# Re-peeling of the batch loop on all engines, one shared semaphore for the DRAM writes, and lighter synchronisation in the FFN tail

A Trainium2 kernel in raw Bass, reviewed for correctness before it was run.

## The reference

~~~python
import numpy as np
import jax
import jax.numpy as jnp
def _softmax(x, axis=-1):
    return jax.nn.softmax(x, axis=axis)
def _gelu(x):
    return jax.nn.gelu(x, approximate=True)
def _silu(x):
    return jax.nn.silu(x)
def _sigmoid(x):
    return jax.nn.sigmoid(x)
def _layernorm(x, axis=-1, eps=1e-05):
    m = jnp.mean(x, axis=axis, keepdims=True)
    v = jnp.var(x, axis=axis, keepdims=True)
    return (x - m) / jnp.sqrt(v + eps)
def _scatter_add(tgt, idx, src, axis=0):
    return tgt.at[idx].add(src)
def _segment_sum(src, seg, n):
    return jax.ops.segment_sum(src, seg, n)
kernel_name = 'mk_adaln_d1_jaxref_r8_48aafe'
def setup_inputs(seed: int=0):
    np.random.seed(seed)
    _w = jnp.asarray
    def _L0_attn_setup():
        import jax, jax.numpy as jnp
        import numpy as np
        D_MODEL = 128
        NUM_HEADS = 16
        HEAD_DIM = D_MODEL // NUM_HEADS
        key = jax.random.key(seed)
        ks = jax.random.split(key, 5)
        B, S = (1, 512)
        scale = 0.02
        return {'x': jax.random.normal(ks[0], (B, S, D_MODEL), dtype=jnp.float32), 'w_q': jax.random.normal(ks[1], (D_MODEL, D_MODEL), dtype=jnp.float32) * scale, 'w_k': jax.random.normal(ks[2], (D_MODEL, D_MODEL), dtype=jnp.float32) * scale, 'w_v': jax.random.normal(ks[3], (D_MODEL, D_MODEL), dtype=jnp.float32) * scale, 'w_o': jax.random.normal(ks[4], (D_MODEL, D_MODEL), dtype=jnp.float32) * scale}
    _L0_attn_in = _L0_attn_setup()
    def _L0_ffn_setup():
        import jax, jax.numpy as jnp
        import numpy as np
        E = 8
        TOP_K = 2
        ROUTE_SCALE = 1.0
        ALPHA = 1.702
        LIMIT = 7.0
        D = 128
        F = 128
        B, S = (2, 128)
        def swiglu(h):
            g = jnp.minimum(h[..., ::2], LIMIT)
            l = jnp.clip(h[..., 1::2], -LIMIT, LIMIT)
            return g * jax.nn.sigmoid(ALPHA * g) * (l + 1.0)
        if __name__ == '__main__':
            out = reference(**setup_inputs())
            print(out.shape, out.dtype)
        key = jax.random.key(seed)
        ks = jax.random.split(key, 16)
        sd = 1.0 / np.sqrt(D)
        sf = 1.0 / np.sqrt(F)
        return {'x': jax.random.normal(ks[0], (B, S, D), jnp.float32), 'gate_w': jax.random.normal(ks[1], (E, D), jnp.float32) * sd, 'gate_b': jax.random.normal(ks[2], (E,), jnp.float32) * 0.01, 'w1': jax.random.normal(ks[3], (E, 2 * F, D), jnp.float32) * sd, 'b1': jax.random.normal(ks[4], (E, 2 * F), jnp.float32) * 0.01, 'w3': jax.random.normal(ks[5], (E, 2 * F, D), jnp.float32) * sd, 'b3': jax.random.normal(ks[6], (E, 2 * F), jnp.float32) * 0.01, 'w2': jax.random.normal(ks[7], (E, D, F), jnp.float32) * sf, 'b2': jax.random.normal(ks[8], (E, D), jnp.float32) * 0.01, 'sw1': jax.random.normal(ks[9], (2 * F, D), jnp.float32) * sd, 'sb1': jax.random.normal(ks[10], (2 * F,), jnp.float32) * 0.01, 'sw3': jax.random.normal(ks[11], (2 * F, D), jnp.float32) * sd, 'sb3': jax.random.normal(ks[12], (2 * F,), jnp.float32) * 0.01, 'sw2': jax.random.normal(ks[13], (D, F), jnp.float32) * sf, 'sb2': jax.random.normal(ks[14], (D,), jnp.float32) * 0.01}
    _L0_ffn_in = _L0_ffn_setup()
    _L0_c = _w((lambda *s: np.random.randn(*s).astype(np.float32) * 0.05)(8, 128))
    _L0_wmod = _w((lambda *s: np.random.randn(*s).astype(np.float32) * 0.05)(128, 6 * 128) * 128 ** (-0.5))
    _d = {'L0_attn_x': _L0_attn_in['x'], 'L0_attn_w_q': _L0_attn_in['w_q'], 'L0_attn_w_k': _L0_attn_in['w_k'], 'L0_attn_w_v': _L0_attn_in['w_v'], 'L0_attn_w_o': _L0_attn_in['w_o'], 'L0_ffn_gate_w': _L0_ffn_in['gate_w'], 'L0_ffn_gate_b': _L0_ffn_in['gate_b'], 'L0_ffn_w1': _L0_ffn_in['w1'], 'L0_ffn_b1': _L0_ffn_in['b1'], 'L0_ffn_w3': _L0_ffn_in['w3'], 'L0_ffn_b3': _L0_ffn_in['b3'], 'L0_ffn_w2': _L0_ffn_in['w2'], 'L0_ffn_b2': _L0_ffn_in['b2'], 'L0_ffn_sw1': _L0_ffn_in['sw1'], 'L0_ffn_sb1': _L0_ffn_in['sb1'], 'L0_ffn_sw3': _L0_ffn_in['sw3'], 'L0_ffn_sb3': _L0_ffn_in['sb3'], 'L0_ffn_sw2': _L0_ffn_in['sw2'], 'L0_ffn_sb2': _L0_ffn_in['sb2'], 'L0_c': _L0_c, 'L0_wmod': _L0_wmod}
    _x0 = _d['L0_attn_x']
    _d['L0_attn_x'] = jax.random.normal(jax.random.fold_in(jax.random.key(seed), 1), (8, 256, 128), dtype=_x0.dtype)
    del _x0
    return _d
def reference(L0_attn_x, L0_attn_w_q, L0_attn_w_k, L0_attn_w_v, L0_attn_w_o, L0_ffn_gate_w, L0_ffn_gate_b, L0_ffn_w1, L0_ffn_b1, L0_ffn_w3, L0_ffn_b3, L0_ffn_w2, L0_ffn_b2, L0_ffn_sw1, L0_ffn_sb1, L0_ffn_sw3, L0_ffn_sb3, L0_ffn_sw2, L0_ffn_sb2, L0_c, L0_wmod):
    def _L0_attn_ref(x, w_q, w_k, w_v, w_o):
        import jax, jax.numpy as jnp
        import numpy as np
        D_MODEL = 128
        NUM_HEADS = 16
        HEAD_DIM = D_MODEL // NUM_HEADS
        B, S, _ = x.shape
        q = x @ w_q.T
        k = x @ w_k.T
        v = x @ w_v.T
        q = q.reshape(B, S, NUM_HEADS, HEAD_DIM)
        k = k.reshape(B, S, NUM_HEADS, HEAD_DIM)
        v = v.reshape(B, S, NUM_HEADS, HEAD_DIM)
        scale = HEAD_DIM ** (-0.5)
        scores = jnp.einsum('bqhd,bkhd->bhqk', q, k) * scale
        weights = jax.nn.softmax(scores, axis=-1)
        out = jnp.einsum('bhqk,bkhd->bqhd', weights, v)
        concat = out.reshape(B, S, D_MODEL)
        return concat @ w_o.T
    def _L0_ffn_ref(x, gate_w, gate_b, w1, b1, w3, b3, w2, b2, sw1, sb1, sw3, sb3, sw2, sb2):
        import jax, jax.numpy as jnp
        import numpy as np
        E = 8
        TOP_K = 2
        ROUTE_SCALE = 1.0
        ALPHA = 1.702
        LIMIT = 7.0
        D = 128
        F = 128
        B, S = (2, 128)
        def swiglu(h):
            g = jnp.minimum(h[..., ::2], LIMIT)
            l = jnp.clip(h[..., 1::2], -LIMIT, LIMIT)
            return g * jax.nn.sigmoid(ALPHA * g) * (l + 1.0)
        if __name__ == '__main__':
            out = reference(**setup_inputs())
            print(out.shape, out.dtype)
        inp_shape = x.shape
        xt = x.reshape(-1, D)
        logits = xt @ gate_w.T
        scores = jax.nn.softmax(logits.astype(jnp.float32), axis=-1)
        biased = scores + gate_b.astype(jnp.float32)
        idx = jax.lax.top_k(biased, TOP_K)[1]
        weights = (jnp.take_along_axis(scores, idx, axis=-1) * ROUTE_SCALE).astype(x.dtype)
        cw = jnp.sum(jax.nn.one_hot(idx, E, dtype=x.dtype) * weights[..., None], axis=1)
        h1 = jnp.einsum('td,efd->etf', xt, w1) + b1[:, None, :]
        h3 = jnp.einsum('td,efd->etf', xt, w3) + b3[:, None, :]
        a = swiglu(h1 * h3)
        y = jnp.einsum('etf,edf->etd', a, w2) + b2[:, None, :]
        routed = jnp.einsum('te,etd->td', cw, y)
        sh = swiglu((xt @ sw1.T + sb1) * (xt @ sw3.T + sb3))
        shared = sh @ sw2.T + sb2
        return (routed + shared).reshape(inp_shape)
    x = L0_attn_x
    mod = (_silu(L0_c) @ L0_wmod).reshape(L0_c.shape[0], 6, 1, -1)
    sa, ca, ga, sb, cb, gb = (mod[:, 0], mod[:, 1], mod[:, 2], mod[:, 3], mod[:, 4], mod[:, 5])
    ga = (2 * (ga >= 0) - 1) * jnp.maximum(jnp.abs(ga), 0.25)
    gb = (2 * (gb >= 0) - 1) * jnp.maximum(jnp.abs(gb), 0.25)
    h = _layernorm(x, axis=-1) * (1 + ca) + sa
    x = x + ga * _L0_attn_ref(h, L0_attn_w_q, L0_attn_w_k, L0_attn_w_v, L0_attn_w_o)
    h = _layernorm(x, axis=-1) * (1 + cb) + sb
    x = x + gb * _L0_ffn_ref(h, L0_ffn_gate_w, L0_ffn_gate_b, L0_ffn_w1, L0_ffn_b1, L0_ffn_w3, L0_ffn_b3, L0_ffn_w2, L0_ffn_b2, L0_ffn_sw1, L0_ffn_sb1, L0_ffn_sw3, L0_ffn_sb3, L0_ffn_sw2, L0_ffn_sb2)
    return x
_drawn_inputs = setup_inputs
def setup_inputs(seed=0):
    import zlib
    import numpy as np
    out = dict(_drawn_inputs(seed))
    spreads = {}
    factors = {'L0_attn_w_q': 8.0,
     'L0_attn_w_k': 8.0,
     'L0_attn_w_v': 8.0,
     'L0_attn_w_o': 8.0,
     'L0_ffn_gate_b': 4.806,
     'L0_ffn_b1': 48.615,
     'L0_ffn_b3': 47.13,
     'L0_ffn_b2': 60.085,
     'L0_ffn_sb1': 8.0,
     'L0_ffn_sb3': 22.643,
     'L0_ffn_sb2': 25.507}
    for name, (base, spread) in spreads.items():
        noise = np.random.default_rng([zlib.crc32(name.encode()), seed]).standard_normal(out[name].shape)
        drawn = base * np.exp(spread * noise) if base else spread * noise
        out[name] = jnp.asarray(drawn.astype(out[name].dtype))
    for name, factor in factors.items():
        out[name] = (out[name] * factor).astype(out[name].dtype)
    return out
~~~

## The kernel before

This version passed the check below.

Parts that the change does not touch are left out, as marked.

~~~python
from contextlib import ExitStack
import concourse.bass as bass
from concourse import mybir
def block_kernel(nc, x_d, w4_d, cT_d, wmod_d, w13_d, w2_d, b13_d, b2_d, sb2_d, gw_d, gb_d, ident_d, cols_d, rev_d, y_d):
    fp32, f32r = mybir.dt.float32, mybir.dt.float32r
    ALU, ACT, AX = mybir.AluOpType, mybir.ActivationFunctionType, mybir.AxisListType
    P = 128
    D = x_d.shape[2]
    NT = x_d.shape[1]
    NB = cT_d.shape[1]
    TB = NT // NB
    S = TB * P
    HD = 8
    H = D // HD
    G = 4
    J = H // G
    SCALE = float(HD) ** -0.5
    EPS = 1e-5
    NE = gw_d.shape[1]
    NX = NE + 1
    CT = 4
    CW = CT * P
    NC = NT // CT
    ALPHA, LIMIT = 1.702, 7.0
    SLOTS = H
    DMA = 16
    cwd = nc.dram_tensor("cw_scratch", (NE, NT * P), fp32, kind="Internal").ap()
    ctx = ExitStack()
    with ctx:
        def sb(name, shape, dt=fp32):
            return ctx.enter_context(nc.sbuf_tensor(name, shape, dt))
        def sem(name):
            return ctx.enter_context(nc.semaphore(name))
# ... lines 34 to 55 left out
        cols = sb("cols", [P, 3 + J])
        rev = sb("rev", [P, NE])
        zcol = sb("zcol", [P, 1])
        xn = sb("xn", [P, TB, D])
# ... lines 60 to 67 left out
        V = [Vb[:, n] for n in range(2)]
        M = sb("M", [P, 2, TB, H])
        mhl = sb("mhl", [8, 2, 2, S], f32r)
        OT = sb("OT", [P, G, S])
# ... lines 72 to 85 left out
        sb2 = sb("sb2", [P, 1])
        gwT = sb("gwT", [P, NE])
        gwh = sb("gwh", [P, NE], f32r)
        gwl = sb("gwl", [P, NE], f32r)
        gbb = sb("gbb", [P, NE])
        NF = 21
        F = sb("F", [P, NF, CW])
        w13 = F[:, 0:NX, :]
        PE_RING = 8
        pt = [F[:, NX + n, :] for n in range(PE_RING)]
        R = 3
        t1g, t1l, pg, pl, X, sg, av = [[F[:, R * k + n, :] for n in range(R)] for k in range(7)]
        cwB = sb("cwB", [P, R, CW])
        H2h = Kx[:, 0, 0:H // 2, :].rearrange("p a b -> p (a b)")
        H2l = Kx[:, 0, H // 2:H, :].rearrange("p a b -> p (a b)")
        gan = F[:, NX + PE_RING:NX + PE_RING + 2, :].rearrange("p a b -> p (a b)")
        wmod = F[:, NX + PE_RING + 2:NX + PE_RING + 4, :].rearrange("p a b -> p (a b)")[:, 0:6 * D]\
            .rearrange("p (a b) -> p a b", a=6)
        cwT = Vb[:].rearrange("p a t h r -> p (a t h r)")
        xn2 = [OT[:, 0:2, :].rearrange("p a b -> p (a b)"), OT[:, 2:4, :].rearrange("p a b -> p (a b)")]
        hf2 = [siluB[:, 0:4, :].rearrange("p a b -> p (a b)"), siluB[:, 4:8, :].rearrange("p a b -> p (a b)")]
        zb = ga_b[:, 0:4, :].rearrange("p a b -> p (a b)")
        yo = ga_b[:, 4:8, :]
        lg = sb("lg", [P, NT, NE])
        sc = sb("sc", [P, NT, NE])
        bi = sb("bi", [P, NT, NE])
        eq = sb("eq", [P, NT, NE])
        oh = [sb(f"oh{n}", [P, NT, NE]) for n in range(2)]
        cw = sb("cw", [P, NT, NE])
        r1 = [sb(f"r1_{n}", [P, NT]) for n in range(7)]
        bank = [ctx.enter_context(nc.psum_tensor(f"bank{n}", [P, 512], fp32)) for n in range(8)]
        S_BANK, ST_BANK, PV_BANK, A_BANK, O_BANK, T_BANK = 0, 2, 4, 5, 6, 7
        Y_BANK, Z_BANK = 6, 7
        x_in = [sem(f"x_in{n}") for n in range(4)]
        names = ("c_in w4_in cst_in w13_in ffn_in "
                 "idle_zero wsplit wrep_done silu_sig silu_done silu_bc mod_mm mod_done ga_mm gb_chain ga_chain "
                 "st1_done mv1_done std_in std_done rstd_done "
                 "xn_ready xnT_done h_ready hl_ready qk_mm hi_ready stage_ready copied "
                 "s_mm max_done mT_done m_split st_mm exp_done v_mm v_ready "
                 "pv_mm ot_ready otr_mm rd_ready cc_ready cT_mm cch_ready ccl_ready o_mm rt_ready x2_ready st2_done "
                 "w13hi w13lo gwsplit mv2_done std2_in std2_done rstd2_done "
                 "xn2_ready x2T_done h2_ready h2l_ready gate_mm route exp_gate cw_done cwT_mm cwT_done cwd_out "
                 "g_mm l_mm t1g_ready t1l_ready pg_ready gm_ready pl_ready lc_ready sg_ready x_ready yx_ready a_ready "
                 "w2_mm y_ready z_ready zT_done yo_ready y_out ga_ready gb_ready cwT_zero").split()
        s = {n: sem(n) for n in names}
        mrow = [sem(f"mrow{n}") for n in range(2)]
        cwB_in = [sem(f"cwB_in{n}") for n in range(R)]
        def at_least(e, name, value):
            if isinstance(value, int) and value <= 0:
                return
            e.wait_ge(s[name] if isinstance(name, str) else name, value)
        block = ctx.enter_context(nc.Block())
        def x_before(c, n):
            return NE * c + (n - R if n >= R else n - R + 1)
        def bodies(e, body):
            body(0, 0)
            with e.Fori(0, (NB - 4) // 2) as i:
                body(2 * i + 1, 1)
                body(2 * i + 2, 0)
            for b in range(NB - 3, NB):
                body(b, b % 2)
        def has(b, stage_of):
            return not isinstance(b, int) or 0 <= b + stage_of < NB
        @block.sync
        def _(e):
            e.dma_start(cT[:], cT_d).then_inc(s["c_in"], DMA)
            q = NT // 4
            for n in range(4):
                e.dma_start(xs[:, n * q:(n + 1) * q, :], x_d[:, n * q:(n + 1) * q, :]).then_inc(x_in[n], DMA)
                if n == 0:
                    e.dma_start(wmod, wmod_d).then_inc(s["c_in"], DMA)
                    e.dma_start(w4[:], w4_d).then_inc(s["w4_in"], DMA)
                    for dst, src in ((ident, ident_d), (cols, cols_d), (rev, rev_d)):
                        e.dma_start(dst[:], src).then_inc(s["cst_in"], DMA)
            e.dma_start(w13, w13_d).then_inc(s["w13_in"], DMA)
            e.dma_start(w2[:], w2_d).then_inc(s["ffn_in"], DMA)
            e.dma_start(b13[:], b13_d).then_inc(s["ffn_in"], DMA)
            at_least(e, "cwT_zero", 1)
            e.dma_start(b2[0:NE, :], b2_d).then_inc(s["ffn_in"], DMA)
            e.dma_start(sb2[:], sb2_d).then_inc(s["ffn_in"], DMA)
            e.dma_start(gwT[:], gw_d).then_inc(s["ffn_in"], DMA)
            e.dma_start(gbb[:], gb_d.partition_broadcast(P)).then_inc(s["ffn_in"], DMA)
            def maxima_rows(b, par, half):
                at_least(e, "m_split", 4 * b + 2 * half + 2)
                for part in range(2):
                    for g2 in range(2):
                        e.dma_start(Qst[par][24 + part:P:32, 2 * half + g2, :].bitcast(fp32),
                                    mhl[J * g2:J * g2 + J, half, part, :].bitcast(fp32)).then_inc(mrow[half], DMA)
            maxima_rows(0, 0, 0)
            def body(b, par):
                maxima_rows(b, par, 1)
                if has(b, 1):
                    maxima_rows(b + 1, 1 - par, 0)
            bodies(e, body)
            at_least(e, "cwT_done", NC)
            e.dma_start(cwd, cwT[0:NE, :]).then_inc(s["cwd_out"], DMA)
            at_least(e, "cwd_out", DMA)
            def chunk(c):
                for n in range(1, NX):
                    r = n % R
                    at_least(e, "x_ready", x_before(c, n))
                    e.dma_start(cwB[:, r, :], cwd[n - 1, bass.ds(c * CW, CW)].partition_broadcast(P))\
                     .then_inc(cwB_in[r], DMA)
            def store(c):
                at_least(e, "yo_ready", c + 1)
                e.dma_start(y_d[:, bass.ds(c * CT, CT), :], yo).then_inc(s["y_out"], DMA)
            chunk(0)
            with e.Fori(1, NC) as c:
                chunk(c)
                store(c - 1)
            store(NC - 1)
            at_least(e, "y_out", NC * DMA)
        @block.gpsimd
        def _(e):
            e.memset(zcol[:], 0.0)
            for n in range(2):
                e.memset(V[n], 0.0).then_inc(s["idle_zero"], 1)
            at_least(e, "idle_zero", 2)
            for n in range(2):
                e.memset(V[n][:, :, :, HD:HD + 1], 1.0).then_inc(s["idle_zero"], 1)
            e.memset(b2[:], 0.0).then_inc(s["cwT_zero"], 1)
            def split_w13(n):
                at_least(e, "w13_in", DMA)
                e.tensor_scalar(w13h[:, n, :], w13[:, n, :], 1.0, 0.0, ALU.mult, ALU.add).then_inc(s["w13hi"], 1)
                at_least(e, "w13hi", n + 1)
                e.tensor_tensor(w13l[:, n, :], w13[:, n, :], w13h[:, n, :].bitcast(fp32), ALU.subtract)\
                 .then_inc(s["w13lo"], 1)
            def copy_group(b, par, g, reuse):
                at_least(e, "stage_ready", 4 * b + (3 if g < 2 else 4))
                if reuse:
                    at_least(e, "st_mm", SLOTS * (b - 2) + J * g + J)
                e.tensor_tensor(Qst[par][:, g, :], stage[:, 0, g, :].bitcast(fp32), zcol[:].to_broadcast([P, S]),
                                ALU.add)
                for j in range(J):
                    last = e.tensor_scalar(Kx[:, par, J * g + j, :], stage[:, 1, g, :].bitcast(fp32),
                                           cols[:, 3 + j:4 + j], 0.0, ALU.mult, ALU.add)
                last.then_inc(s["copied"], 1)
            at_least(e, "cst_in", 3 * DMA)
            for b in range(2):
                for g in range(G):
                    copy_group(b, b, g, False)
            split_w13(0)
            split_w13(1)
            def body(b, par):
                if has(b, 2):
                    for g in range(G):
                        copy_group(b + 2, par, g, True)
                if isinstance(b, int):
                    for n in ([2] if b == 0 else range(3 + 2 * (b - NB + 3), 5 + 2 * (b - NB + 3))):
                        split_w13(n)
            bodies(e, body)
            at_least(e, "pv_mm", G * NB)
            e.memset(cwT, 0.0).then_inc(s["cwT_zero"], 1)
            def expert(c, n):
                r = n % R
                k = NX * c + n
                if n > 0:
                    at_least(e, "gm_ready", k + 1)
                    at_least(e, cwB_in[r], DMA * (len(range(r or R, NX, R)) * c + len(range(r or R, n + 1, R))))
                    at_least(e, "a_ready", k - R + 1)
                    e.tensor_tensor(X[r], pg[r], cwB[:, r, :], ALU.mult).then_inc(s["x_ready"], 1)
            def gate(c, n):
                r = n % R
                k = NX * c + n
                at_least(e, "yx_ready", k + 1)
                at_least(e, "sg_ready", k + 1)
                at_least(e, "w2_mm", k - R + 1)
                e.tensor_tensor(av[r], X[r], sg[r], ALU.mult).then_inc(s["a_ready"], 1)
            def chunk(c):
                for n in range(NX):
                    expert(c, n)
                    if n > 0 or not (isinstance(c, int) and c == 0):
                        k = NX * c + n - 1
                        gate(c, n - 1) if n > 0 else gate(c - 1, NX - 1)
            chunk(0)
            with e.Fori(1, NC) as c:
                chunk(c)
            gate(NC - 1, NX - 1)
        @block.scalar
        def _(e):
            at_least(e, "c_in", 2 * DMA)
            e.activation(sigc[:], cT[:], ACT.Sigmoid).then_inc(s["silu_sig"], 1)
            at_least(e, "mod_mm", 1)
            e.activation(mod[:], bank[0][:, 0:6 * NB].rearrange("p (a b) -> p a b", a=6), ACT.Identity)\
             .then_inc(s["mod_done"], 1)
            at_least(e, "std_in", 1)
            e.activation(std1[:], std1[:], ACT.Sqrt).then_inc(s["std_done"], 1)
            def normed(b, par):
                at_least(e, "xnT_done", b + 1)
                at_least(e, "hl_ready", b)
                src = bank[A_BANK][:, 0:S]
                e.activation(hf[:], src, ACT.Identity, bias=mod[:, 0, bass.ds(b, 1)],
                             scale=mod1[:, 1, bass.ds(b, 1)]).then_inc(s["h_ready"], 1)
                e.activation(hh[par][:], src, ACT.Identity, bias=mod[:, 0, bass.ds(b, 1)],
                             scale=mod1[:, 1, bass.ds(b, 1)]).then_inc(s["h_ready"], 1)
            def hi_part(b, n):
                at_least(e, "qk_mm", 4 * b + n + 1)
                at_least(e, "stage_ready", 4 * b + n - 1)
                e.activation(hiS[n % 2][:], bank[A_BANK][:].rearrange("p (a b) -> p a b", a=2), ACT.Identity,
                             bias=cols[:, 2:3] if n >= 2 else 0.0).then_inc(s["hi_ready"], 1)
            def values(b, par):
                at_least(e, "v_mm", b + 1)
# ... lines 288 to 312 left out
            values(0, 0)
            def body(b, par):
                for i in range(SLOTS):
                    exps(b, i)
# ... lines 317 to 326 left out
                    if i == 13 and has(b, 1):
                        values(b + 1, 1 - par)
            bodies(e, body)
            attended(NB - 1, G - 1)
            concat_hi(NB - 1)
            at_least(e, "std2_in", 1)
            e.activation(std2[:], std2[:], ACT.Sqrt).then_inc(s["std2_done"], 1)
            for c in range(NC):
                at_least(e, "x2T_done", c + 1)
                if c >= 2:
                    at_least(e, "h2l_ready", c - 1)
                for k in range(CW // S):
                    b = c * (CW // S) + k
                    src = bank[c % 2][:, k * S:(k + 1) * S]
                    e.activation(hf2[c % 2][:, k * S:(k + 1) * S], src, ACT.Identity, bias=mod[:, 3, b:b + 1],
                                 scale=mod1[:, 4, b:b + 1])
                    e.activation(H2h[:, c * CW + k * S:c * CW + (k + 1) * S], src, ACT.Identity,
                                 bias=mod[:, 3, b:b + 1], scale=mod1[:, 4, b:b + 1]).then_inc(s["h2_ready"], 1)
            at_least(e, "route", 2)
            e.activation(sc[:], lg[:], ACT.Exp).then_inc(s["exp_gate"], 1)
            at_least(e, "cwT_zero", 2)
            for c in range(NC):
                at_least(e, "cwT_mm", c + 1)
                e.activation(cwT[0:NE, c * CW:(c + 1) * CW], bank[c][0:NE, :], ACT.Identity)\
                 .then_inc(s["cwT_done"], 1)
            def chunk(c):
                for n in range(NX):
                    r = n % R
                    k = NX * c + n
                    at_least(e, "g_mm", k + 1)
                    at_least(e, "pg_ready", k - R + 1)
                    e.activation(t1g[r], bank[2 * ((2 * n) % R)][:], ACT.Identity, bias=b13[:, n, 0:1])\
                     .then_inc(s["t1g_ready"], 1)
                    if n > 0 or not isinstance(c, int):
                        sigmoid(c, n - 1) if n > 0 else sigmoid(c - 1, NX - 1)
                    if n == 2 and not isinstance(c, int):
                        scaled(c - 1)
                    at_least(e, "l_mm", k + 1)
                    at_least(e, "pl_ready", k - R + 1)
                    e.activation(t1l[r], bank[2 * ((2 * n + 1) % R)][:], ACT.Identity, bias=b13[:, n, 1:2])\
                     .then_inc(s["t1l_ready"], 1)
            def sigmoid(c, n):
                k = NX * c + n
                at_least(e, "gm_ready", k + 1)
                at_least(e, "a_ready", k - R + 1)
                e.activation(sg[n % R], pg[n % R], ACT.Sigmoid, scale=ALPHA).then_inc(s["sg_ready"], 1)
            def scaled(c):
                at_least(e, "y_ready", c + 1)
                at_least(e, "zT_done", c)
                for k in range(CW // S):
                    b = c * (CW // S) + k
                    last = e.activation(zb[:, k * S:(k + 1) * S], bank[Y_BANK][:, k * S:(k + 1) * S], ACT.Identity,
                                        bias=gbias[:, bass.ds(b, 1)], scale=gb_t[:, bass.ds(b, 1)])
                last.then_inc(s["z_ready"], 1)
            chunk(0)
            with e.Fori(1, NC) as c:
                chunk(c)
            sigmoid(NC - 1, NX - 1)
            scaled(NC - 1)
        @block.vector
        def _(e):
            at_least(e, "silu_sig", 1)
            e.tensor_tensor(siluT[:], cT[:], sigc[:], ALU.mult).then_inc(s["silu_done"], 1)
            at_least(e, "silu_done", 1)
            e.tensor_copy(siluB[:], siluT[:].unsqueeze(2).to_broadcast([P, NB, P])).then_inc(s["silu_bc"], 1)
            at_least(e, "w4_in", DMA)
            e.tensor_copy(w4h[:], w4[:]).then_inc(s["wsplit"], 1)
            e.memset(wrep[0][:].bitcast(fp32), 0.0)
            e.memset(wrep[1][:].bitcast(fp32), 0.0).then_inc(s["wsplit"], 1)
            at_least(e, "wsplit", 2)
            e.tensor_tensor(w4l[:], w4[:], w4h[:].bitcast(fp32), ALU.subtract).then_inc(s["wsplit"], 1)
            at_least(e, "wsplit", 3)
            for n, w in enumerate((w4h, w4l)):
                for c in range(3):
                    last = e.tensor_copy(wrep[n][:, :, :, c, :],
                                         w[:, 0:2, :].bitcast(fp32).rearrange("p a (h d) -> p a h d", h=H))
            last.then_inc(s["wrep_done"], 1)
            at_least(e, "mod_done", 1)
            e.tensor_scalar(mod1[:], mod[:], 1.0, None, ALU.add).then_inc(s["mod_done"], 1)
            for t in range(NT):
                if t % 4 == 0:
                    at_least(e, x_in[t // 4], DMA)
                last = e.bn_stats(st1[:, t, :], xs[:, t, :])
            last.then_inc(s["st1_done"], 1)
            at_least(e, "st1_done", 1)
            for t in range(NT):
                last = e.bn_aggr(mv1[:, t, :], st1[:, t, :])
            last.then_inc(s["mv1_done"], 1)
# ... lines 415 to 419 left out
            def normalise(b):
                at_least(e, "xnT_done", b)
                for k in range(TB):
                    t = TB * b + k
                    last = e.tensor_scalar(xn[:, k, :], xs[:, bass.ds(t, 1), :].rearrange("p a d -> p (a d)"),
                                           mv1[:, bass.ds(t, 1), 0], rstd1[:, bass.ds(t, 1)],
                                           ALU.subtract, ALU.mult)
                last.then_inc(s["xn_ready"], 1)
# ... lines 428 to 465 left out
            def residual(b):
                at_least(e, "o_mm", b + 1)
                e.tensor_tensor(rt[:], bank[O_BANK][:, 0:TB * D].rearrange("p (t d) -> p t d", t=TB),
                                ga_b[:, bass.ds(b, 1), :].to_broadcast([P, TB, D]), ALU.mult)\
                 .then_inc(s["rt_ready"], 1)
                at_least(e, "rt_ready", b + 1)
                xt = xs[:, bass.ds(TB * b, TB), :]
                e.tensor_tensor(xt, rt[:], xt, ALU.add).then_inc(s["x2_ready"], 1)
            def stats2(b):
                at_least(e, "x2_ready", b + 1)
                for k in range(TB):
                    t = TB * b + k
                    last = e.bn_stats(st2[:, bass.ds(t, 1), :].rearrange("p a k -> p (a k)"),
                                      xs[:, bass.ds(t, 1), :].rearrange("p a d -> p (a d)"))
                last.then_inc(s["st2_done"], 1)
            at_least(e, "cst_in", 3 * DMA)
# ... lines 482 to 489 left out
            for k in range(2):
# ... lines 491 to 499 left out
                e.scalar_tensor_tensor(out=flat[:, half], in0=flat[:, half], scalar=-1.0, in1=gan[:, half],
                                       op0=ALU.add, op1=ALU.mult).then_inc(s["ga_ready"], 1)
            gb = mod[:, 5, :]
            e.tensor_scalar(gneg[:], gb, -1.0, None, ALU.mult).then_inc(s["gb_chain"], 1)
# ... lines 504 to 512 left out
            at_least(e, "ffn_in", 6 * DMA)
            e.tensor_scalar(gbias[:], gb_t[:], sb2[:, 0:1], None, ALU.mult).then_inc(s["gb_ready"], 1)
            e.tensor_copy(gwh[:], gwT[:]).then_inc(s["gwsplit"], 1)
            at_least(e, "gwsplit", 1)
# ... lines 517 to 519 left out
            maxima_parts(0, 0)
            def body(b, par):
                for i in range(SLOTS):
                    if has(b, 1):
# ... lines 524 to 540 left out
                    if i == 12 and has(b, -1):
                        stats2(b - 1)
            bodies(e, body)
            divided(NB - 1, 0)
            divided(NB - 1, 1)
# ... lines 546 to 557 left out
            def h2_lo(c):
                at_least(e, "h2_ready", 2 * c + 2)
                e.tensor_tensor(H2l[:, c * CW:(c + 1) * CW], hf2[c % 2],
                                H2h[:, c * CW:(c + 1) * CW].bitcast(fp32), ALU.subtract).then_inc(s["h2l_ready"], 1)
            for c in range(NC):
                if c >= 2:
                    at_least(e, "x2T_done", c - 1)
                for k in range(CT):
                    t = c * CT + k
                    last = e.tensor_scalar(xn2[c % 2][:, k * P:(k + 1) * P], xs[:, t, :], mv2[:, t, 0:1],
                                           rstd2[:, t:t + 1], ALU.subtract, ALU.mult)
                last.then_inc(s["xn2_ready"], 1)
                if c >= 1:
                    h2_lo(c - 1)
            h2_lo(NC - 1)
            step = [0]
            def link(ins):
# ... lines 575 to 577 left out
            def per_token(v):
                return v[:].unsqueeze(2).to_broadcast([P, NT, NE])
            def per_expert(v):
                return v[:].unsqueeze(1).to_broadcast([P, NT, NE])
            at_least(e, "gate_mm", 1)
            logits = bank[4][:, 0:NT * NE].rearrange("p (t n) -> p t n", t=NT)
            link(e.tensor_reduce(out=r1[0][:], in_=logits, axis=AX.X, op=ALU.max))
            link(e.tensor_tensor(lg[:], logits, per_token(r1[0]), ALU.subtract))
# ... lines 586 to 590 left out
            for n in range(2):
                link(e.tensor_reduce(out=r1[3 + 2 * n][:], in_=bi[:], axis=AX.X, op=ALU.max))
                link(e.tensor_tensor(eq[:], bi[:], per_token(r1[3 + 2 * n]), ALU.is_ge))
                link(e.tensor_tensor(cw[:], eq[:], per_expert(rev), ALU.mult))
                link(e.tensor_reduce(out=r1[4 + 2 * n][:] if n == 0 else r1[0][:], in_=cw[:], axis=AX.X, op=ALU.max))
                link(e.tensor_tensor(oh[n][:], cw[:], per_token(r1[4] if n == 0 else r1[0]), ALU.is_equal))
                if n == 0:
                    link(e.scalar_tensor_tensor(out=bi[:], in0=oh[0][:], scalar=-3.0e38, in1=bi[:],
                                                op0=ALU.mult, op1=ALU.add))
            link(e.tensor_tensor(eq[:], oh[0][:], oh[1][:], ALU.add))
            e.tensor_tensor(cw[:], eq[:], lg[:], ALU.mult).then_inc(s["cw_done"], 1)
            def chunk(c):
                for n in range(NX):
                    r = n % R
                    k = NX * c + n
                    at_least(e, "t1g_ready", k + 1)
                    at_least(e, "sg_ready", k - R + 1)
                    at_least(e, "x_ready", x_before(c, n))
                    e.scalar_tensor_tensor(out=pg[r], in0=bank[2 * ((2 * n) % R) + 1][:], scalar=b13[:, n, 2:3],
                                           in1=t1g[r], op0=ALU.add, op1=ALU.mult).then_inc(s["pg_ready"], 1)
                    at_least(e, "pg_ready", k + 1)
                    e.tensor_scalar(pg[r], pg[r], LIMIT, None, ALU.min).then_inc(s["gm_ready"], 1)
                    if n > 0 or not isinstance(c, int):
                        weighted(c, n - 1) if n > 0 else weighted(c - 1, NX - 1)
                    at_least(e, "t1l_ready", k + 1)
                    e.scalar_tensor_tensor(out=pl[r], in0=bank[2 * ((2 * n + 1) % R) + 1][:], scalar=b13[:, n, 3:4],
                                           in1=t1l[r], op0=ALU.add, op1=ALU.mult).then_inc(s["pl_ready"], 1)
                    at_least(e, "pl_ready", k + 1)
                    e.tensor_scalar(pl[r], pl[r], -LIMIT, LIMIT, ALU.max, ALU.min).then_inc(s["lc_ready"], 1)
                    if n == 4 and not isinstance(c, int):
                        finish(c - 1)
            def weighted(c, n):
                r = n % R
                k = NX * c + n
                at_least(e, "lc_ready", k + 1)
                if n > 0:
                    at_least(e, "x_ready", NE * c + n)
                else:
                    at_least(e, "a_ready", k - R + 1)
                e.scalar_tensor_tensor(out=X[r], in0=pl[r], scalar=1.0, in1=X[r] if n > 0 else pg[r],
                                       op0=ALU.add, op1=ALU.mult).then_inc(s["yx_ready"], 1)
            def finish(c):
                at_least(e, "zT_done", c + 1)
                at_least(e, "y_out", DMA * c)
                e.tensor_tensor(yo, bank[Z_BANK][:].rearrange("p (t d) -> p t d", t=CT),
                                xs[:, bass.ds(c * CT, CT), :], ALU.add).then_inc(s["yo_ready"], 1)
            chunk(0)
            with e.Fori(1, NC) as c:
                chunk(c)
            weighted(NC - 1, NX - 1)
            finish(NC - 1)
        @block.tensor
        def _(e):
            def product(out, hi, lo, rhi, rlo):
                e.matmul(out, hi, rhi, start=True, stop=False)
                e.matmul(out, lo, rhi, start=False, stop=False)
                return e.matmul(out, hi, rlo, start=False, stop=True)
            at_least(e, "silu_done", 1)
            at_least(e, "c_in", 2 * DMA)
            for k in range(6):
                last = e.matmul(bank[0][:, k * NB:(k + 1) * NB], wmod[:, k, :], siluT[:], start=True, stop=True)
            last.then_inc(s["mod_mm"], 1)
            at_least(e, "silu_bc", 1)
            for b in range(NB):
                last = e.matmul(bank[6 + b // 4][:, (b % 4) * D:(b % 4 + 1) * D], siluB[:, b, :], wmod[:, 2, :],
                                start=True, stop=True)
            last.then_inc(s["ga_mm"], 1)
            def normedT(b):
                at_least(e, "xn_ready", b + 1)
                at_least(e, "v_ready", b - 1)
                if isinstance(b, int) and b == 1:
                    at_least(e, "stage_ready", 4)
                for k in range(TB):
                    last = e.transpose(bank[A_BANK][:, k * P:(k + 1) * P], xn[:, k, :], ident[:])
                last.then_inc(s["xnT_done"], 1)
            def qk_step(b, par, n):
                at_least(e, "hl_ready", b + 1)
                at_least(e, "stage_ready", 4 * b + n)
                qk, half = n // 2, n % 2
                for k in range(2):
                    g = 2 * half + k
                    wh = wrep[0][:, qk, J * g:J * g + J].rearrange("p h c d -> p (h c d)")
                    wl = wrep[1][:, qk, J * g:J * g + J].rearrange("p h c d -> p (h c d)")
                    last = product(bank[A_BANK][:, k * S:(k + 1) * S], wh, wl, hh[par][:], hl[par][:])
                last.then_inc(s["qk_mm"], 1)
            def values(b, par):
                last_row = isinstance(b, int) and b == NB - 1
                at_least(e, "stage_ready", 4 * (b + 1 if last_row else b + 2))
                for k in range(TB):
                    tk = slice(k * P, (k + 1) * P)
# ... lines 681 to 724 left out
            def attendedT(b, qt):
# ... lines 726 to 728 left out
                if isinstance(b, int) and b == 0:
                    at_least(e, "ga_ready", 2)
                for g in range(G):
                    last = e.transpose(bank[O_BANK][:, g * P:(g + 1) * P], OT[:, g, qt * P:(qt + 1) * P], ident[:])
                last.then_inc(s["otr_mm"], 1)
            def concatT(b):
                at_least(e, "cc_ready", TB * b + TB)
                at_least(e, "ccl_ready", b)
                if isinstance(b, int) and b == NB - 1:
                    at_least(e, "m_split", 4 * NB)
                else:
                    at_least(e, "m_split", 4 * (b + 2))
                for k in range(TB):
# ... lines 742 to 758 left out
            for i in range(SLOTS):
                scores_q(0, 0, i)
            at_least(e, "ga_ready", 2)
            maximaT(0, 0, 0)
            def body(b, par):
                for i in range(SLOTS):
                    if has(b, 1):
# ... lines 766 to 785 left out
                    if i == 12 and has(b, 1):
                        values(b + 1, 1 - par)
            bodies(e, body)
            attend(NB - 1, (NB - 1) % 2, G - 1)
            attendedT(NB - 1, 0)
# ... lines 791 to 793 left out
            def gate(c):
                at_least(e, "h2l_ready", c + 1)
                for k in range(CT):
                    t = c * CT + k
                    tk = slice(t * P, (t + 1) * P)
                    last = product(bank[4][:, t * NE:(t + 1) * NE], H2h[:, tk], H2l[:, tk], gwh[:], gwl[:])
                if c == NC - 1:
                    last.then_inc(s["gate_mm"], 1)
            at_least(e, "gwsplit", 2)
            for c in range(NC):
                at_least(e, "xn2_ready", c + 1)
                if c >= 2:
                    at_least(e, "h2_ready", 2 * (c - 1))
                for k in range(CT):
                    last = e.transpose(bank[c % 2][:, k * P:(k + 1) * P], xn2[c % 2][:, k * P:(k + 1) * P], ident[:])
                last.then_inc(s["x2T_done"], 1)
                if c >= 1:
                    gate(c - 1)
            gate(NC - 1)
            at_least(e, "cw_done", 1)
            for c in range(NC):
                for k in range(CT):
                    last = e.transpose(bank[c][0:NE, k * P:(k + 1) * P], cw[:, c * CT + k, :], ident[:])
                last.then_inc(s["cwT_mm"], 1)
            def first_layer(c, n):
                rhi, rlo = H2h[:, bass.ds(c * CW, CW)], H2l[:, bass.ds(c * CW, CW)]
                for part, done in ((0, "g_mm"), (1, "l_mm")):
                    u = 2 * n + part
                    prev = u - R
                    k = NX * c + prev // 2
                    at_least(e, "pl_ready" if prev % 2 else "pg_ready", k + 1)
                    for m in range(2):
                        w = slice((2 * m + part) * P, (2 * m + part + 1) * P)
                        last = product(bank[2 * (u % R) + m][:], w13h[:, n, w], w13l[:, n, w], rhi, rlo)
                    last.then_inc(s[done], 1)
            def second_layer(c, n):
                at_least(e, "a_ready", NX * c + n + 1)
                if n == 0:
                    at_least(e, "z_ready", c)
                e.matmul(bank[Y_BANK][:], w2[:, n, :], av[n % R], start=n == 0, stop=False).then_inc(s["w2_mm"], 1)
                if n == NX - 1:
                    e.matmul(bank[Y_BANK][:], b2[:], cwT[:, bass.ds(c * CW, CW)], start=False, stop=True)\
                     .then_inc(s["y_ready"], 1)
            def backT(c):
                at_least(e, "z_ready", c + 1)
                at_least(e, "yo_ready", c)
                for k in range(CT):
                    last = e.transpose(bank[Z_BANK][:, k * P:(k + 1) * P], zb[:, k * P:(k + 1) * P], ident[:])
                last.then_inc(s["zT_done"], 1)
            LAG = 2
            def chunk(c):
                for n in range(NX):
                    first_layer(c, n)
                    if n >= LAG:
                        second_layer(c, n - LAG)
                    elif not isinstance(c, int):
                        second_layer(c - 1, NX + n - LAG)
                    if n == 3 and not isinstance(c, int):
                        backT(c - 1)
            at_least(e, "w13lo", NX)
            at_least(e, "cwT_done", NC)
            chunk(0)
            with e.Fori(1, NC) as c:
                chunk(c)
            for n in range(NX - LAG, NX):
                second_layer(NC - 1, n)
            backT(NC - 1)
def kernel(**inputs):
    import numpy as np
    import concourse.bacc as _bacc
    from concourse import mybir as _mybir
    from concourse.bass_utils import run_bass_kernel_spmd as _run
    a = {k: np.asarray(v) for k, v in inputs.items()}
    x = a["L0_attn_x"]
    B, S, D = x.shape
    P = 128
    NT = B * S // P
    x_l = x.reshape(NT, P, D).transpose(1, 0, 2)
    w4 = np.stack([a["L0_attn_w_" + n].T for n in "qkvo"], axis=1)
    E, F2, _ = a["L0_ffn_w1"].shape
    w1 = np.concatenate([a["L0_ffn_sw1"][None], a["L0_ffn_w1"]])
    w3 = np.concatenate([a["L0_ffn_sw3"][None], a["L0_ffn_w3"]])
    w13 = np.concatenate([w1[:, 0::2], w1[:, 1::2], w3[:, 0::2], w3[:, 1::2]], axis=1).transpose(2, 0, 1)
    b1 = np.concatenate([a["L0_ffn_sb1"][None], a["L0_ffn_b1"]])
    b3 = np.concatenate([a["L0_ffn_sb3"][None], a["L0_ffn_b3"]])
# ... lines 879 to 894 left out
    for name, v in ins.items():
        v = np.ascontiguousarray(v)
        arrays[f"in_{name}"] = v
        args.append(nc.dram_tensor(f"in_{name}", v.shape, _mybir.dt.from_np(v.dtype), kind="ExternalInput").ap())
    args.append(nc.dram_tensor("out_y", (P, NT, D), _mybir.dt.float32, kind="ExternalOutput").ap())
# ... lines 900 to 904 left out
~~~

## The change

The attention loop is peeled evenly: batches 0 and 1 in front, pairs (even, odd) inside `Fori`, and the last two batches behind. The w13 splits on gpsimd are redistributed to fit. The scratch write of the combine weights and the output stores now count on one semaphore, `dram_out`, with the waits shifted by one DMA. Two waits in `scaled` and `backT` are dropped because other waits already imply their ordering.

~~~diff
--- before.py
+++ after.py
@@ -125,9 +125,9 @@
                  "pv_mm ot_ready otr_mm rd_ready cc_ready cT_mm cch_ready ccl_ready o_mm rt_ready x2_ready st2_done "
                  "w13hi w13lo gwsplit mv2_done std2_in std2_done rstd2_done "
                  "xn2_ready x2T_done h2_ready h2l_ready gate_mm route exp_gate cw_done cwT_mm cwT_done cwd_out "
                  "g_mm l_mm t1g_ready t1l_ready pg_ready gm_ready pl_ready lc_ready sg_ready x_ready yx_ready a_ready "
-                 "w2_mm y_ready z_ready zT_done yo_ready y_out ga_ready gb_ready cwT_zero").split()
+                 "w2_mm y_ready z_ready zT_done yo_ready dram_out ga_ready gb_ready cwT_zero").split()
         s = {n: sem(n) for n in names}
         mrow = [sem(f"mrow{n}") for n in range(2)]
         cwB_in = [sem(f"cwB_in{n}") for n in range(R)]
         def at_least(e, name, value):
@@ -137,13 +137,14 @@
         block = ctx.enter_context(nc.Block())
         def x_before(c, n):
             return NE * c + (n - R if n >= R else n - R + 1)
         def bodies(e, body):
-            body(0, 0)
+            for b in range(2):
+                body(b, b)
             with e.Fori(0, (NB - 4) // 2) as i:
-                body(2 * i + 1, 1)
                 body(2 * i + 2, 0)
-            for b in range(NB - 3, NB):
+                body(2 * i + 3, 1)
+            for b in range(NB - 2, NB):
                 body(b, b % 2)
         def has(b, stage_of):
             return not isinstance(b, int) or 0 <= b + stage_of < NB
         @block.sync
@@ -177,25 +178,25 @@
                 if has(b, 1):
                     maxima_rows(b + 1, 1 - par, 0)
             bodies(e, body)
             at_least(e, "cwT_done", NC)
-            e.dma_start(cwd, cwT[0:NE, :]).then_inc(s["cwd_out"], DMA)
-            at_least(e, "cwd_out", DMA)
+            e.dma_start(cwd, cwT[0:NE, :]).then_inc(s["dram_out"], DMA)
+            at_least(e, "dram_out", DMA)
             def chunk(c):
                 for n in range(1, NX):
                     r = n % R
                     at_least(e, "x_ready", x_before(c, n))
                     e.dma_start(cwB[:, r, :], cwd[n - 1, bass.ds(c * CW, CW)].partition_broadcast(P))\
                      .then_inc(cwB_in[r], DMA)
             def store(c):
                 at_least(e, "yo_ready", c + 1)
-                e.dma_start(y_d[:, bass.ds(c * CT, CT), :], yo).then_inc(s["y_out"], DMA)
+                e.dma_start(y_d[:, bass.ds(c * CT, CT), :], yo).then_inc(s["dram_out"], DMA)
             chunk(0)
             with e.Fori(1, NC) as c:
                 chunk(c)
                 store(c - 1)
             store(NC - 1)
-            at_least(e, "y_out", NC * DMA)
+            at_least(e, "dram_out", (NC + 1) * DMA)
         @block.gpsimd
         def _(e):
             e.memset(zcol[:], 0.0)
             for n in range(2):
@@ -230,9 +231,9 @@
                 if has(b, 2):
                     for g in range(G):
                         copy_group(b + 2, par, g, True)
                 if isinstance(b, int):
-                    for n in ([2] if b == 0 else range(3 + 2 * (b - NB + 3), 5 + 2 * (b - NB + 3))):
+                    for n in {0: (2,), 1: (3,), NB - 2: (4, 5), NB - 1: (6, 7, 8)}[b]:
                         split_w13(n)
             bodies(e, body)
             at_least(e, "pv_mm", G * NB)
             e.memset(cwT, 0.0).then_inc(s["cwT_zero"], 1)
@@ -371,9 +372,8 @@
                 at_least(e, "a_ready", k - R + 1)
                 e.activation(sg[n % R], pg[n % R], ACT.Sigmoid, scale=ALPHA).then_inc(s["sg_ready"], 1)
             def scaled(c):
                 at_least(e, "y_ready", c + 1)
-                at_least(e, "zT_done", c)
                 for k in range(CW // S):
                     b = c * (CW // S) + k
                     last = e.activation(zb[:, k * S:(k + 1) * S], bank[Y_BANK][:, k * S:(k + 1) * S], ACT.Identity,
                                         bias=gbias[:, bass.ds(b, 1)], scale=gb_t[:, bass.ds(b, 1)])
@@ -630,9 +630,9 @@
                 e.scalar_tensor_tensor(out=X[r], in0=pl[r], scalar=1.0, in1=X[r] if n > 0 else pg[r],
                                        op0=ALU.add, op1=ALU.mult).then_inc(s["yx_ready"], 1)
             def finish(c):
                 at_least(e, "zT_done", c + 1)
-                at_least(e, "y_out", DMA * c)
+                at_least(e, "dram_out", DMA * (c + 1))
                 e.tensor_tensor(yo, bank[Z_BANK][:].rearrange("p (t d) -> p t d", t=CT),
                                 xs[:, bass.ds(c * CT, CT), :], ALU.add).then_inc(s["yo_ready"], 1)
             chunk(0)
             with e.Fori(1, NC) as c:
@@ -835,9 +835,8 @@
                     e.matmul(bank[Y_BANK][:], b2[:], cwT[:, bass.ds(c * CW, CW)], start=False, stop=True)\
                      .then_inc(s["y_ready"], 1)
             def backT(c):
                 at_least(e, "z_ready", c + 1)
-                at_least(e, "yo_ready", c)
                 for k in range(CT):
                     last = e.transpose(bank[Z_BANK][:, k * P:(k + 1) * P], zb[:, k * P:(k + 1) * P], ident[:])
                 last.then_inc(s["zT_done"], 1)
             LAG = 2
~~~

## The check

The check is the build for the chip, then a run in the instruction-level simulator with its race detector on. The run must end, and the outputs must be finite and agree with the reference within bounds. The ways it can end:

A. it passes
B. a data race: two accesses to the same memory (SBUF, PSUM or DRAM) that nothing orders, a PSUM bank conflict among them
C. a semaphore race: a wait that different increments can meet, or an increment or clear that is not ordered with a wait and can change what the wait sees
D. deadlock or hang: instructions wait on each other for ever, whether the build finds the cycle, the simulator stops, or the run times out
E. NaN or inf turns up in an output or on the way
F. wrong values: finite, but they differ from the reference by more than the check allows
G. a read of memory that was never written or still holds another tile's data, or an access out of bounds
H. the build refuses the kernel: no space, an operand or instruction that the hardware rules do not allow, or a check of the builder such as low-precision accumulation
I. the chip stops the program with an error

## The review, before the run

The shapes give NB=8, TB=2, NT=16, NC=4, NX=9, R=3.

**`scaled(c)` without `zT_done >= c`.** ACT writes `zb`, and PE reads it in `backT(c-1)`.
- The remaining wait is `at_least(e, "y_ready", c + 1)`. PE raises it in `second_layer(c, NX-1)`, which sits in chunk c+1 at n=1, or after the loop for c=3.
- `backT(c-1)` sits in chunk c at n=3, earlier in PE program order.
- The Trainium skill (TensorE: Matmul & The Clock Gate) says matmuls complete in program order. The kernel already relies on this wherever only `last` carries the increment.
- So `y_ready = c+1` implies the transposes of c-1 are done. Closed.

**`backT(c)` without `yo_ready >= c`.** PE writes `Z_BANK`, and DVE reads it in `finish(c-1)`, in DVE chunk c after `pl` of n=4.
- `backT(c)` still waits `z_ready >= c+1`, raised by ACT's `scaled(c)`.
- In chunk c+1, ACT runs `sigmoid(c+1, 1)` before `scaled(c)`. That sigmoid waits `gm_ready >= 9(c+1)+2`, a DVE increment in the chunk after the one that holds `finish(c-1)`.
- For c=3, `sigmoid(3, 8)` precedes `scaled(3)`, and its `gm_ready` of 36 comes after `finish(2)` at n=4 of chunk 3.
- A second path exists on PE. `first_layer(c+1, 0)` has prev=-3 and waits `pl_ready >= 9(c+1)-1`, which is also after `finish(c-1)`. For c=3, `first_layer(3, 8)` waits `pl_ready >= 34`.
- So neither the `Z_BANK` data nor the bank itself is shared unordered. Closed.

**`dram_out`.** The `cwd` write adds 16, and sync waits for 16 before anything else increments.
- `finish(c)` waits `DMA * (c + 1)`, which is `cwd` plus stores 0..c-1.
- `store(c)` is issued only after `yo_ready >= c+1`, hence after `finish(c)`. When DVE waits, every issued increment is needed to reach the value, so no other mix can meet it.
- Two stores are never in flight together.
- `finish(0)` now waits for 16 where it had no wait. The `cwd` write depends only on `cwT_done`, so no cycle forms.
- The final wait is 5*16=80, which is 1+4 DMAs. `cwd_out` stays allocated but unused, which is harmless.

**`bodies`.** The order is 0, 1 | (2,3), (4,5) | 6, 7. Each batch appears once, and parity equals b%2.
- Dynamic b is now 2..5, so `has(b, 2)` reaches 7 and `has(b, -1)` reaches 1. Both are in range.
- `copy_group(b + 2, ...)` at b=5 handles batch 7, and `bass.ds` on a token tile for batch 7 ends at 15.
- `values(b + 1)` with `last_row` is still reached from static b=6.
- `concatT` has its special case at NB-1. If it runs one batch late, b=7 gives `m_split >= 32`, which equals 4*NB.
- In `attendedT`, if body 1 calls it for batch 0, that batch is now an int and the `ga_ready >= 2` wait fires. PE has already passed that wait before `maximaT(0, 0, 0)`.
- Sync's `maxima_rows` counts are linear in b and do not depend on where the loop is peeled.

**w13 splits.** 0 and 1 come early, then `{0: (2,), 1: (3,), NB - 2: (4, 5), NB - 1: (6, 7, 8)}`.
- That is nine in ascending order, so `w13hi >= n+1` is met by the right increment and `w13lo` reaches NX=9.
- Static b takes only 0, 1, 6, 7, so no key is missing.
- `w13` in `F[:, 0:9]` is overwritten only after `g_mm`, which follows `w13lo >= 9`.

**Numerics, dtypes, first writes.** No operand, shape or accumulation flag changes.

**Least trusted place.** The left-out body lines deserve the least trust. The old peel kept dynamic b at or below NB-4. A hidden lookahead of three, for example `normalise(b + 3)` under `has(b, 3)`, would now be traced for b=5 and touch batch 8. The visible lookahead is at most two: the gpsimd copies use b+2. `normedT`'s wait `v_ready >= b-1` also fits a call for b+2 within body b. An even number of peeled batches was needed anyway, which explains the old three. A hidden special case for static b=5 is the smaller risk.

Chances: A 84%, B 4%, C 2%, D 3%, E 1%, F 2%, G 3%, H 1%, I 0%.
Forecast: A

## The result

The version passed the check.

## Why

With the shapes behind NB=8, NC=4, NX=9 and R=3, each changed wait can be followed by count.

**`zb` after the dropped `zT_done`.** ACT writes `zb` in `scaled(c)`, and PE last reads it in `backT(c-1)`.
- The remaining wait is `at_least(e, "y_ready", c + 1)`.
- PE raises that count in `second_layer(c, 8)`, at n=1 of chunk c+1, or after the loop for c=3.
- `backT(c-1)` stands at n=3 of chunk c, so it is earlier in PE order.
- The slip would be to place `backT(c-1)` after `second_layer(c, 8)`. `y_ready` would then say nothing about the transposes.

**`Z_BANK` after the dropped `yo_ready`.** DVE reads the bank in `finish(c-1)`, at n=4 of chunk c. PE rewrites it in `backT(c)`.
- One path is `at_least(e, "z_ready", c + 1)`. In chunk c+1 ACT runs `sigmoid(c+1, 1)` before `scaled(c)`, and that sigmoid waits for `gm_ready` 9(c+1)+2. DVE raises this count after `finish(c-1)`.
- A second path is PE's own `first_layer(c+1, 0)`. Its prev is -3, so it waits for `pl_ready` 9(c+1)-1, which belongs to n=7 of DVE chunk c.
- For c=3 the two counts are `gm_ready` 36 and `pl_ready` 34. The `pl` instruction just before `finish(2)` raises 32, so both lie later.
- The slip would be to move `finish` so far back that every DVE count which PE or ACT waits for before `backT(c)` came before it, the later waits of `first_layer` and `second_layer` included. For c=3, PE could then write the bank during DVE's read.

**The shared `dram_out`.** The scratch write gives 16, and sync waits for 16 before it issues anything else that counts there.
- `at_least(e, "dram_out", DMA * (c + 1))` asks for the scratch write plus stores 0 to c-1.
- `store(c)` cannot be issued before `finish(c)`, because it waits for `yo_ready` c+1. The wait therefore asks for every increment issued so far, and no other mix reaches it.
- Keeping `DMA * c` would have broken this. `finish(3)` would pass at 48, on the scratch write and stores 0 and 1, and could overwrite `yo` while store 2 reads it.
- The end waits for `(NC + 1) * DMA` = 80, which is one scratch write and four stores. At 64 the kernel could end before the last store landed.

**The peel.** The order is 0, 1, then (2, 3) and (4, 5), then 6, 7. Parity stays b%2, and no batch is missed or repeated.
- `has` is always true for a dynamic b. With b from 2 to 5, the shown lookahead of 2 ends at batch 7 and `stats2(b - 1)` starts at batch 1.
- Widening the loop by one more batch at its end would have called for `copy_group(b + 2, ...)` on batch 8.

**The splits.** The table `{0: (2,), 1: (3,), NB - 2: (4, 5), NB - 1: (6, 7, 8)}` has a key for each static batch. With 0 and 1 done before the loop it gives nine splits in rising order, so PE's wait for `w13lo` 9 is met. A missing split would leave PE waiting.

The slips named here are not run. The pass covers the left-out body lines too, but those lines cannot be traced here. It also does not show which of the two `Z_BANK` paths the race detector used, or whether the change saves time.

## On a chip

The dropped `zT_done` wait rests on PE finishing its instructions in program order, which the Trainium skill (TensorE: Matmul & The Clock Gate) states for matmuls. The `Z_BANK` order also needs `finish` to have read the bank before later DVE instructions raise their counts; the code shows only the program order there. No chip run is shown, so timing and overlap on silicon stay open.

## The review in hindsight

The forecast was right. What decided it was replacing each dropped wait by a counted path: `y_ready` behind `backT(c-1)` in PE order for `zb`, and `gm_ready` or `pl_ready` behind `finish(c-1)` for `Z_BANK`. The last chunk was worked out separately, where the code runs outside the loop. The argument that `dram_out` must reach the sum of everything issued closed the semaphore race.

One remark is muddled: "An even number of peeled batches was needed anyway, which explains the old three." The old code peeled one batch in front and three behind, four in all, and the new code peels two and two. Nothing in the forecast hung on it. The suspicion of a lookahead of three in the left-out lines was fairly marked as unproven, and the pass rules out any that would have broken the check.

## What to carry to other kernels

When a wait is dropped as implied, name the remaining wait, find the instruction that raises it, and check that the protected access stands earlier on the raising engine, or is tied to it through further waits, and that it is finished before the count rises, including the last trip outside the loop. When two kinds of DMA come to share a semaphore, check for each wait that no other mix of the increments can meet it, and recount every threshold; the Trainium skill (DMA: Bandwidth & Descriptors) warns that two DMAs in flight on one semaphore can fill each other's count. When a loop is re-peeled, list the dynamic indices and add the largest lookahead to the last one, since guards on static indices do not act there.
